# A change to a kernel

A Trainium2 kernel in raw Bass. Each change is traced through the code before it is run; then its result is given, and at the end why.

## The inputs

From the reference program:

~~~python
kernel_name = 'mk_seq_postln_d1_jaxref_r4_906d6c'
~~~

The reference program's inputs, by name, type and shape:

~~~text
L0_attn_x: float32 [8, 512, 256]
L0_attn_W_in: float32 [256, 768]
L0_attn_b_in: float32 [768]
L0_attn_short_w: float32 [768, 3]
L0_attn_short_b: float32 [768]
L0_attn_W1: float32 [3, 64]
L0_attn_b1: float32 [64]
L0_attn_f1: float32 [64]
L0_attn_W2: float32 [64, 64]
L0_attn_b2: float32 [64]
L0_attn_f2: float32 [64]
L0_attn_W3: float32 [64, 256]
L0_attn_b3: float32 [256]
L0_attn_filter_bias: float32 [256]
L0_attn_W_out: float32 [256, 256]
L0_attn_b_out: float32 [256]
L0_ffn_gate_w: float32 [16, 256]
L0_ffn_w1: float32 [16, 128, 256]
L0_ffn_w3: float32 [16, 128, 256]
L0_ffn_w2: float32 [16, 256, 128]
L0_ffn_sw1: float32 [128, 256]
L0_ffn_sw3: float32 [128, 256]
L0_ffn_sw2: float32 [256, 128]
~~~

## The kernel

This version passes the check below. Parts that the changes do not touch are left out, as marked.

~~~python
from contextlib import ExitStack
import numpy as np
import concourse.bass as bass
from concourse import mybir
F32 = mybir.dt.float32
F32R = mybir.dt.float32r
I32 = mybir.dt.int32
U32 = mybir.dt.uint32
ALU = mybir.AluOpType
ACT = mybir.ActivationFunctionType
AXX = mybir.AxisListType.X
P = 128
B, L, D = 8, 512, 256
TT = L // P
DC = D // P
UC = 3 * DC
NF = L // 2 // P
HF = 64
E, TOPK, HID = 16, 4, 128
PARTS = TOPK + 1
NTOK = B * L
ROW = D + 2
UNROLL = 8
AT_H, AT_A, AT_Y = 2, 4, 5
PAIRS = UNROLL // 2
RING = 2 * UNROLL
# ... lines 27 to 33 left out
TFULL = (CUTS[0] * L * TOPK - E * (P - 1)) // P // UNROLL
GTILE = [CUTS[1] * L * TOPK // P // UNROLL * UNROLL]
GTILE.append(NTILE - GTILE[0])
SPARE = NTILE - B * L * TOPK // P
REGION = B * L + P
NROWS = E * REGION + SPARE * P
SEG = NCLASS * E
W13, W2 = E * DC * 2 * HID, E * D
# ... lines 42 to 47 stand in the diff
PI2_HI, PI2_MID, PI2_LO = 6.28125, 0.0019350051879882812, 3.019916050561733e-07
PI_MAX = 3.1415925
def shape_constants():
# ... lines 51 to 83 left out
def after(eng, sem, value):
    if not isinstance(value, int) or value > 0:
        eng.wait_ge(sem, value)
# ... lines 87 to 90 left out
def build(nc, io, out):
    ctx = ExitStack()
    with ctx:
        def sb(name, shape, dt=F32):
            return ctx.enter_context(nc.sbuf_tensor(name, shape, dt))
        def sem(name):
            return ctx.enter_context(nc.semaphore(name))
        rows_d = nc.dram_tensor("expert_rows", [NROWS, ROW], F32, kind="Internal").ap()
        parts_d = nc.dram_tensor("token_parts", [NTOK * PARTS + NPAD, D], F32, kind="Internal").ap()
        w_out = sb("w_out", [P, DC, D])
# ... lines 101 to 106 stand in the diff
        fpar = sb("fpar", [HF, 4])
        bout = sb("bout", [P, D])
        ident = sb("ident", [P, P])
# ... lines 110 to 113 left out
        dest = sb("dest", [P, TT * TOPK], I32)
# ... lines 115 to 131 left out
        row = sb("row", [P, TT, TOPK, ROW])
        x1T = sb("x1T", [P, DC, L])
# ... lines 134 to 146 left out
        aT = sb("aT", [P, L])
# ... lines 148 to 168 left out
        tab_row = bout[0:1, 0:NTILE].bitcast(I32)
        tab_e = sb("tab_e", [1, 2 * AT_Y + NTILE + 2 * UNROLL], I32)
        pad_row = sb("pad_row", [1, E], I32)
# ... lines 172 to 180 stand in the diff
            w_in_lo = ab_("w_in_lo", [P, DC, 3 * D], F32R)
            xT_hi = ab_("xT_hi", [P, DC, L], F32R)
            xT = as_read("xT", [P, DC, L])
            xT_lo = ab_("xT_lo", [P, DC, L], F32R)
            spec = ab_("spec", [P, NF, 2, 2 * D])
            even = ab_("even", [P, NF, 2 * D])
            V = ab_("V", [P, 2, 2 * D])
            x1c = ab_("x1c", [P, DC, L])
            vc = ab_("vc", [P, DC, L])
            zt = ab_("zt", [P, TT, D])
            prodA = ab_("prodA", [P, 2, 2 * D])
            prodB = ab_("prodB", [P, 2, 2 * D])
            x0 = [ab_(f"x0_{q}", [P, DC, L]) for q in range(2)]
            Y = ab_("Y", [P, NF, 2, 2 * D])
            mats = ab_("mats", [P, TT + 2 * NF, L])
            fwd, inv = mats[:, 0:TT, :], mats[:, TT:, :]
            yx = ab_("yx", [P, DC, L])
        w13_lo = sb("w13_lo", [P, W13], F32R)
# ... lines 199 to 206 stand in the diff
        taT_hi = sb("taT_hi", [P, 2, 2, P], F32R)
        taT_lo = sb("taT_lo", [P, 2, 2, P], F32R)
        row_last = sb("row_last", [P, TT, TOPK, ROW])
        later = row_last[:, :, :, :].rearrange("p t k r -> p (t k r)")
        ob = [later[:, 0:TT * D].rearrange("p (t d) -> p t d", d=D), xtok[:, :, :]]
# ... lines 212 to 218 stand in the diff
                             "ld_ffn", "ld_moe", "ld_route", "ld_dump"))
        ld_xT, ld_xhi, pool_xlo = sem("ld_xT"), sem("ld_xhi"), sem("pool_xlo")
        first_hi, first_lo = sem("first_hi"), sem("first_lo")
        ld_xtok = sem("ld_xtok")
        ln_bn, ln_mv, ln_var, ln_sd, ln_rstd, ln_nmr = (
            sem(n) for n in ("ln_bn", "ln_mv", "ln_var", "ln_sd", "ln_rstd", "ln_nmr"))
        k_mm, k_arg, k_sin, k_filt, k_fwd, k_even, k_sum, zeroed = (
            sem(n) for n in ("k_mm", "k_arg", "k_sin", "k_filt", "k_fwd", "k_even", "k_sum", "zeroed"))
        pe_u, pe_fwd, pe_y, pe_x1T, pe_gate, pe_h, pe_zT, pe_o, pe_sh, pe_rank = (
            sem(n) for n in ("pe_u", "pe_fwd", "pe_y", "pe_x1T", "pe_gate", "pe_h", "pe_zT", "pe_o",
                             "pe_sh", "pe_rank"))
        act_u, act_s, act_even, act_x1T, act_exp, act_silu, act_zT, act_x1, act_row = (
            sem(n) for n in ("act_u", "act_s", "act_even", "act_x1T", "act_exp", "act_silu", "act_zT", "act_x1", "act_row"))
        dve_V, dve_mul, dve_prod, dve_Y, dve_conv, dve_z, dve_y, dve_lg, dve_aT, dve_top, dve_r, dve_acc, dve_slot, dve_row = (
            sem(n) for n in ("dve_V", "dve_mul", "dve_prod", "dve_Y", "dve_conv", "dve_z", "dve_y", "dve_lg", "dve_aT", "dve_top",
                             "dve_r", "dve_acc", "dve_slot", "dve_row"))
        pool_xb, pool_conv, pool_seen, dve_seen = (sem(n) for n in ("pool_xb", "pool_conv", "pool_seen", "dve_seen"))
        act_tap = sem("act_tap")
        scattered = sem("scattered")
        stored = [sem(f"stored{q}") for q in range(2)]
        cut_made, tabled, padded, tab_made, tab_ready = sem("cut_made"), sem("tabled"), sem("padded"), sem("tab_made"), sem("tab_ready")
        ld_xt = [sem(f"ld_xt{q}") for q in range(RING)]
        t_xT, t_h, t_aT, t_y = (sem(n) for n in ("t_xT", "t_h", "t_aT", "t_y"))
# ... lines 242 to 248 stand in the diff
        end_mv, end_var, end_root, end_nmr = (sem(n) for n in ("end_mv", "end_var", "end_root", "end_nmr"))
        end_ld = [sem(f"end_ld{t}") for t in range(TT)]
        pe_sum, act_sum = sem("pe_sum"), sem("act_sum")
        ARG_N, TOP_N, SLOT_N = 7, 2 * TT + 4, 5
        TAB_AT = ((0, 3, 7, 11), (17, 22, 26, 30))
        ZEROED = 8 + UC
        BATCH_ROWS = 16 * TT * TOPK
# ... lines 256 to 288 left out
        def has_next(i):
            return not (isinstance(i, int) and i >= B - 1)
        def two_next(i):
            return not (isinstance(i, int) and i >= B - 2)
        def is_end(i):
            return isinstance(i, int) and i == B - 1
        def has_this(i):
            return not (isinstance(i, int) and i == B)
        def x1_bank(i, c):
            return c if is_end(i) else 6 + c
# ... lines 299 to 305 stand in the diff
                    turn(g, j, q, h, *b)
                    if b:
                        last(*b, 2 * j)
# ... lines 309 to 340 left out
        def _(sp):
# ... lines 342 to 371 left out
            def body(i, q, h):
# ... lines 373 to 376 left out
                if isinstance(i, int) and i == LAST_B + 1:
# ... lines 378 to 381 left out
                    for n in range(NPART):
                        sp.dma_start(w13_lo[:, n * PART:(n + 1) * PART].bitcast(F32).rearrange("p (e c n) -> p e c n", e=k, c=DC),
                                     io["w13"][n * k:(n + 1) * k].rearrange("e (c p) n -> p e c n", p=P)).then_inc(ld_w13[n], 16)
                    sp.wait_ge(pe_fwd, 2 * NF * B)
                    sp.wait_ge(dve_Y, 2 * NF * B)
                    sp.dma_start(w2_lo[:, :].bitcast(F32).rearrange("p (e d) -> p e d", e=E),
                                 io["w2"].rearrange("e h d -> h e d")).then_inc(ld_w2, 16)
                    table_row(0)
                if has_next(i):
                    sp.wait_ge(dve_r, 2 * (i + 1))
# ... lines 392 to 396 left out
            sp.wait_ge(scattered, BATCH_ROWS * CUTS[0])
            sp.wait_ge(tab_ready, 32)
            sp.wait_ge(dve_r, 2 * B)
            first_row, pad_at, calls = [], [], []
            def turn(g, j, q, h, *b):
                if not back(g, j, q, h, 0):
                    return
                if j == 0:
                    if isinstance(g, int) and g == TFULL:
                        sp.wait_ge(scattered, BATCH_ROWS * B)
                        sp.wait_ge(padded, 16 * E)
                        sp.wait_ge(tab_ready, 64)
                    calls.append(g)
                    first_row[:] = load_several(sp, tab_row[0:1, bass.ds(g * UNROLL, UNROLL)], UNROLL,
                                                f"row{len(calls)}", NROWS - P)
                after(sp, t_a, 2 * (g * PAIRS + j + 1) - RING)
                for u in (2 * j, 2 * j + 1):
                    sp.dma_start(xt[:, q * UNROLL + u, :], rows_d[bass.ds(first_row[u], P), :]).then_inc(ld_xt[q * UNROLL + u], 16)
                if isinstance(g, int) and 3 <= g < 3 + SPREAD:
# ... lines 416 to 459 left out
        def _(pool):
# ... lines 461 to 485 left out
            def body(i, q, h):
                if is0(i):
                    pool.dma_start(w13_hi[:, :].rearrange("p (e c n) -> p e c n", e=E, c=DC),
                                   io["w13"].rearrange("e (c p) n -> p e c n", p=P)).then_inc(ld_moe, 16)
                    pool.dma_start(w2_hi[:, :].rearrange("p (e d) -> p e d", e=E),
                                   io["w2"].rearrange("e h d -> h e d")).then_inc(ld_moe, 16)
# ... lines 492 to 499 left out
                if not is0(i):
                    pool.wait_ge(dve_slot, SLOT_N * i)
                    pool.wait_ge(dve_row, 3 * i)
                    late = isinstance(i, int) and i >= B - 1
# ... lines 504 to 506 left out
                    for n in range(TT * TOPK):
                        if late and n % TOPK == 0:
                            pool.wait_ge(act_row, TT * (i - 1) + n // TOPK + 1)
                        scatter(n, 1 - q, row_of(i - 1))
            def scatter(n, q, src):
                pool.indirect_dma_start(
                    out=rows_d, out_offset=bass.IndirectOffsetOnAxis(ap=slot[q][:, n:n + 1], axis=0),
                    in_=src[:, n // TOPK, n % TOPK, :], in_offset=None).then_inc(scattered, 16)
            batches(pool, body, 3, B - 3)
            def turn(g, j, q, h, *b):
                pair = back(g, j, q, h, AT_Y)
                if pair:
                    _, v, q_, _, k = pair
                    pool.wait_ge(t_goes, k + 1)
                    pool.wait_ge(t_yc, k + 1)
# ... lines 522 to 544 left out
        def _(pe_e):
            te_ = nc.tensor
            def forward(f, src, done, i=0):
                for s in range(2):
# ... lines 549 to 551 left out
                    for part in range(2):
                        for t in range(2):
                            mm = te_.matmul(ps[:, part * D:(part + 1) * D],
# ... lines 555 to 557 left out
            def project_u(i, pieces=range(UC)):
                for n in pieces:
# ... lines 560 to 570 left out
                    for c in range(DC):
                        for part, (w, x) in enumerate(((w_in_hi, xT_hi), (w_in_lo, xT_hi), (w_in_hi, xT_lo))):
                            mm = te_.matmul(bank[n % 2][:, :], w[:, c, m * P:(m + 1) * P], x[:, c, :],
                                            start=(c == 0 and part == 0), stop=(c == DC - 1 and part == 2))
                    mm.then_inc(pe_u, 1)
            def first_piece(m):
                for part, (w, x) in enumerate(((w_in_hi, xT_hi), (w_in_lo, xT_hi), (w_in_hi, xT_lo))):
                    pe_e.wait_ge(first_lo if part else first_hi, (2 + DC, DC, DC + 1)[part])
                    for c in range(DC):
                        mm = te_.matmul(bank[0][:, :], w[:, c, m * P:(m + 1) * P], x[:, c, :],
                                        start=(c + part == 0), stop=(c == DC - 1 and part == 2))
                mm.then_inc(pe_u, 1)
            def transpose_z(i):
# ... lines 584 to 587 left out
                for t in range(TT):
                    at = t // 2 + (t % 2) * 2 * P
                    for c in range(DC):
                        mm = te_.transpose(bank[zT_bank(i) + t // 2][:, (t % 2) * D + c * P:(t % 2) * D + (c + 1) * P],
# ... lines 592 to 594 left out
            def project_out(i):
                pe_e.wait_ge(dve_y, DC * (i + 1))
                for t in range(TT):
                    for c in range(DC):
                        mm = te_.matmul(bank[4 + t // 2][:, (t % 2) * D:(t % 2 + 1) * D],
# ... lines 600 to 608 left out
            te_.matmul(bank[5][0:HF, :], fw2, h1T, start=True, stop=True).then_inc(k_mm, 1)
# ... lines 610 to 613 left out
            for t in range(TT):
                at = t // 2 + (t % 2) * 2 * P
                mm = te_.matmul(bank[2 + t // 2][:, (t % 2) * D:(t % 2 + 1) * D], h2T[:, at:at + 2 * P - 1:2],
                                fw3, start=True, stop=True)
                if t % 2:
                    mm.then_inc(k_mm, 1)
# ... lines 620 to 630 left out
            def body(i, q, h):
                if has_this(i):
                    pe_e.wait_ge(act_zT, 2 * (i + 1))
                    after(pe_e, dve_aT, i - 1)
                    for f in range(NF):
                        if is0(i):
                            pe_e.wait_ge(k_sum, 2 * (f + 1))
# ... lines 638 to 643 stand in the diff
                        gates(i)
                if has_this(i):
                    after(pe_e, dve_r, 2 * i)
                    for f in range(NF):
                        pe_e.wait_ge(dve_Y, 2 * (NF * i + f + 1))
                        for c in range(DC):
                            for s in range(2):
                                for part in range(2):
                                    mm = te_.matmul(bank[4 + c][:, s * 2 * P:(s + 1) * 2 * P],
                                                    Y[:, f, s, part * D + c * P:part * D + (c + 1) * P],
                                                    inv[:, part * NF + f, s * 2 * P:(s + 1) * 2 * P],
                                                    start=(f + s + part == 0), stop=(f == NF - 1 and s + part == 2))
                            if f == NF - 1:
                                mm.then_inc(pe_y, 1)
                if is_end(i):
                    ranks(i, 6)
                    project_out(i)
# ... lines 661 to 669 stand in the diff
                if has_next(i):
                    transpose_z(i + 1)
                if has_this(i) and not is_end(i):
                    project_out(i)
# ... lines 674 to 679 stand in the diff
                    pe_e.wait_ge(dve_acc, 2 * (i - 1))
                elif has_this(i):
                    pe_e.wait_ge(dve_V, 2 * NF * (i + 1))
                else:
                    pe_e.wait_ge(dve_slot, SLOT_N * (i - 1))
                for c in range(DC):
                    for t in range(TT):
                        mm = te_.transpose(bank[x1_bank(i, c)][:, t * P:(t + 1) * P],
                                           x1[1 - q][:, t, c * P:(c + 1) * P], ident[:, :])
                    mm.then_inc(pe_x1T, 1)
            def gates(i, to=0):
                pe_e.wait_ge(act_x1T, 2 * i)
                if has_next(i):
                    pe_e.wait_ge(act_u, UC * (i + 2))
                    after(pe_e, dve_acc, 2 * (i - 1))
                for t in range(TT):
                    for c in range(DC):
                        mm = te_.matmul(bank[to][:, t * E:(t + 1) * E], x1T[:, c, t * P:(t + 1) * P],
                                        gate[:, c, :], start=(c == 0), stop=(c == DC - 1))
                mm.then_inc(pe_gate, 1)
# ... lines 700 to 713 stand in the diff
            def ranks(i, to):
                pe_e.wait_ge(dve_top, TOP_N * i)
                if has_next(i):
                    pe_e.wait_ge(act_zT, 2 * (i + 2))
                for s in range(TT + 1):
                    at = TT - s
                    mm = te_.matmul(bank[to][:, 0:(TT + 1) * E], (ones if s else tri)[:, :],
                                    maskp[:, at:at + TT + 1, :].rearrange("p t e -> p (t e)"),
                                    start=(s == 0), stop=(s == TT))
                mm.then_inc(pe_rank, 1)
# ... lines 724 to 730 stand in the diff
                te_.matmul(ps, x_hi, w_lo, start=False, stop=False)
                return te_.matmul(ps, x_lo, w_hi, start=False, stop=last)
            expert, calls, summed = [], [], []
            def load_experts(g):
                calls.append(g)
                n = 2 * (PAIRS - AT_H + AT_Y)
                expert[:] = load_several(pe_e, tab_e[0:1, bass.ds(g * UNROLL, n)], n, f"expert{len(calls)}", E - 1)
            def turn(g, j, q, h, *b):
# ... lines 739 to 741 left out
                if pair:
                    _, v, _, _, k = pair
                    if isinstance(k, int) and k == 0:
                        pe_e.wait_ge(dve_slot, SLOT_N * B)
# ... lines 746 to 748 left out
                    for a in range(2):
                        mm = te_.transpose(bank[4 + v % 2][:, a * P:(a + 1) * P], ta[:, v % 2, a, :], ident[:, :])
                    mm.then_inc(t_aT, 1)
                pair = back(g, j, q, h, AT_H)
# ... lines 753 to 760 stand in the diff
                        for c in range(DC):
                            at = bass.ds(e * (DC * 2 * HID) + c * 2 * HID, 2 * HID)
                            mm = products((w13_hi[:, at], w13_lo[:, at]),
# ... lines 764 to 774 stand in the diff
                        for c in range(DC):
                            mm = te_.transpose(bank[j % 2][:, (a * DC + c) * P:(a * DC + c + 1) * P], xt[:, at, c * P:(c + 1) * P],
                                               ident[:, :])
                    mm.then_inc(t_xT, 1)
                pair = back(g, j, q, h, AT_Y)
                if pair:
                    _, v, _, _, k = pair
                    if isinstance(k, int) and k == 0:
                        pe_e.wait_ge(dve_acc, 2 * B)
                    pe_e.wait_ge(t_alo, k + 1)
                    for a in range(2):
                        at = bass.ds(expert[2 * j + a] * D, D)
                        mm = products((w2_hi[:, at], w2_lo[:, at]), (taT_hi[:, v % 2, a, :], taT_lo[:, v % 2, a, :]),
                                      bank[6 + v % 2][:, a * D:(a + 1) * D], True, True)
                    mm.then_inc(t_y, 1)
# ... lines 790 to 792 left out
            def sum_one(b, t):
# ... lines 794 to 802 left out
                for k in range(PARTS):
                    mm = te_.matmul(bank[4 + t // 2][:, 0:D], ident[:, :], part[k], start=(k == 0), stop=(k == PARTS - 1))
# ... lines 805 to 814 left out
        def _(act):
            sc = nc.scalar
# ... lines 817 to 829 left out
            def short_conv(i, q):
                def first_tap(n):
# ... lines 832 to 840 left out
                    sc.activation(dst, up[n][:, 0:L], ACT.Identity, bias=s_b[:, m:m + 1],
                                  scale=tap(0, m)).then_inc(act_s, 1)
# ... lines 843 to 863 left out
            def store_acc(i, q):
                act.wait_ge(dve_acc, 2 * (i + 1))
                sc.dma_start(parts_d[bass.ds(i * L * PARTS, L * PARTS), :].rearrange("(t p k) d -> p t k d", p=P, k=PARTS)[:, :, TOPK, :],
                             acc[:, :, :]).then_inc(stored[q], 16)
            def copy_zT(i):
                after(act, pe_fwd, 2 * NF * i)
                for h in range(2):
                    act.wait_ge(pe_zT, 2 * i + h + 1)
                    sc.copy(zt[:, 2 * h:2 * h + 2, :].rearrange("p t d -> p (t d)"), bank[zT_bank(i) + h][:, :]).then_inc(act_zT, 1)
            def copy_even(n, f, src, done):
                act.wait_ge(src, 2 * (NF * n + f) + 1)
                after(act, dve_V, 2 * (NF * (n - 1) + f + 1))
                sc.copy(even[:, f, :], bank[SUMS[f][0]][:, :]).then_inc(done, 1)
# ... lines 877 to 881 left out
            def body(i, q, h):
                if has_this(i):
                    copy_even(i, 0, pe_fwd, act_even)
                if not is0(i):
                    act.wait_ge(ln_nmr, i)
                    after(act, dve_acc, 2 * (i - 2))
                    for t in range(TT):
                        sc.activation(x1[1 - q][:, t, :], r[:, t, :], ACT.Identity, bias=nmr[:, t:t + 1],
                                      scale=rstd[:, t:t + 1]).then_inc(act_x1, 1)
                if has_this(i):
                    copy_even(i, 1, pe_fwd, act_even)
                if has_this(i) and not (is0(i) or is1(i)):
# ... lines 894 to 920 stand in the diff
                    fill_rows(i - 1, 1 - q)
# ... lines 922 to 936 stand in the diff
            def turn(g, j, q, h, *b):
                pair = back(g, j, q, h, AT_A)
                if pair:
                    _, v, _, _, k = pair
                    act.wait_ge(t_aT, k + 1)
                    sc.copy(taT_hi[:, v % 2, :, :].rearrange("p a t -> p (a t)"), bank[4 + v % 2][:, 0:2 * P]).then_inc(t_ahi, 1)
                pair = back(g, j, q, h, AT_H)
                if pair:
                    _, v, _, _, k = pair
                    act.wait_ge(t_h, k + 1)
                    sc.activation(tsl[:, v % 2, :, :], bank[2 + v % 2][:, :].rearrange("p (a n) -> p a n", a=2)[:, :, 0:HID],
                                  ACT.Silu).then_inc(t_sl, 1)
                if b and j == 1:
                    copy_sum(b[0], b[1], 1)
                pair = back(g, j, q, h, 0)
                if pair:
# ... lines 953 to 958 stand in the diff
                    sc.copy(goes[:, at:at + 2], xt[:, at:at + 2, D + 1].bitcast(I32)).then_inc(t_goes, 1)
                pair = back(g, j, q, h, AT_Y)
                if pair:
                    g_, v, _, _, k = pair
                    act.wait_ge(t_y, k + 1)
                    for u in (2 * v, 2 * v + 1):
                        after(act, res_out[u], 16 * g_)
                    sc.copy(ty[:, 2 * v:2 * v + 2, :].rearrange("p a d -> p (a d)"), bank[6 + v % 2][:, :]).then_inc(t_yc, 1)
            def copy_sum(b, q, t):
                act.wait_ge(pe_sum, pe_sums(b, t))
                sc.copy(s1[q][:, t, :], bank[4 + t // 2][:, 0:D]).then_inc(act_sum, 1)
            def finish(b, q, h, half):
# ... lines 971 to 973 left out
                for t in range(half * END_HALF, (half + 1) * END_HALF):
                    sc.activation(ob[q][:, t, :], s1[q][:, t, :], ACT.Identity, bias=nmr[:, t:t + 1],
                                  scale=rstd[:, t:t + 1]).then_inc(act_x1, 1)
            def store(b, q):
                act.wait_ge(act_x1, TT * (B + b + 1))
                sc.dma_start(out[bass.ds(b, 1)].rearrange("o (t p) d -> p (o t) d", p=P), ob[q]).then_inc(stored[q], 16)
# ... lines 980 to 988 left out
            def end():
# ... lines 990 to 997 left out
                for n in range(END_HALF):
                    sc.activation(ob[q][:, n, :], s1[q][:, n, :], ACT.Identity, bias=nmr[:, n:n + 1],
                                  scale=rstd[:, n:n + 1]).then_inc(act_x1, 1)
# ... lines 1001 to 1004 left out
                sc.activation(ob[q][:, t, :], s1[q][:, t, :], ACT.Identity, bias=nmr[:, t:t + 1],
                              scale=rstd[:, t:t + 1]).then_inc(act_x1, 1)
            tiles(act, turn, 2, None, last, end)
        @block.vector
        def _(dve):
# ... lines 1010 to 1097 left out
            def product(i, f):
# ... lines 1099 to 1108 left out
                ve.tensor_tensor(split(prodB[:, :, :]), split(V[:, :, :]), split(spec[:, f, :, :])[:, :, ::-1, :],
                                 ALU.mult).then_inc(dve_mul, 1)
# ... lines 1111 to 1118 left out
            def body(i, q, h):
# ... lines 1120 to 1128 left out
                if is_end(i):
                    top(i)
                if has_this(i):
                    after(dve, pe_o, 2 * i)
                    for c in range(DC):
                        dve.wait_ge(pe_y, DC * i + c + 1)
                        dve.wait_ge(pool_conv, 2 * DC * (i + 1))
                        ve.scalar_tensor_tensor(yx[:, c, :].rearrange("p (m s) -> p m s", s=2),
                                                bank[4 + c][:, :].rearrange("p (s m) -> p m s", s=2), f_bias[:, c:c + 1],
                                                x0[q][:, c, :].rearrange("p (m s) -> p m s", s=2),
# ... lines 1139 to 1168 stand in the diff
                    top(i)
                    gated(i)
                residual(i)
                if not is0(i):
                    add_shared(i, q, h)
                norm_scales(i)
                if not is0(i):
                    slots(i, q, h, 6)
                    end_rows(i - 1)
            def low13(n):
                if n % (PART // LOW) == 0:
                    dve.wait_ge(ld_w13[n // (PART // LOW)], 16)
                at = slice(n * LOW, (n + 1) * LOW)
                ve.tensor_tensor(w13_lo[:, at], w13_lo[:, at].bitcast(F32), w13_hi[:, at].bitcast(F32),
                                 ALU.subtract).then_inc(lo_made, 1)
            def low2(n):
                if n == 0:
                    dve.wait_ge(ld_w2, 16)
                at = slice(n * LOW, (n + 1) * LOW)
                ve.tensor_tensor(w2_lo[:, at], w2_lo[:, at].bitcast(F32), w2_hi[:, at].bitcast(F32),
                                 ALU.subtract).then_inc(lo_made, 1)
            def logits(i, at=0):
                lgt = bank[at][:, 0:TT * E].rearrange("p (t e) -> p t e", e=E)
                dve.wait_ge(pe_gate, i)
                ve.tensor_reduce(out=lmax[:, :], in_=lgt, axis=AXX, op=ALU.max).then_inc(dve_lg, 1)
                dve.wait_ge(dve_lg, 2 * i - 1)
                ve.tensor_tensor(lg[:, :, :], lgt, lmax[:, :].unsqueeze(2).broadcast_to([P, TT, E]),
                                 ALU.subtract).then_inc(dve_lg, 1)
            def top(i):
                n0 = TOP_N * (i - 1)
                dve.wait_ge(act_exp, i)
                dve.sem_inc(dve_seen, 1)
                for t in range(TT):
                    ve.max(m8[:, t, :], ex[:, t, :]).then_inc(dve_top, 1)
                dve.wait_ge(dve_top, n0 + TT)
                ve.tensor_reduce(out=den[:, :], in_=m8[:, :, 0:TOPK], axis=AXX, op=ALU.add).then_inc(dve_top, 1)
                for t in range(TT):
                    ve.max_index(i8[:, t, :], m8[:, t, :], ex[:, t, :]).then_inc(dve_top, 1)
                dve.wait_ge(dve_top, n0 + 2 * TT + 1)
                ve.reciprocal(rden[:, :], den[:, :]).then_inc(dve_top, 1)
                ve.tensor_tensor(onehot[:, :, :, :],
                                 eidx[:, :].unsqueeze(1).unsqueeze(1).broadcast_to([P, TT, TOPK, E]),
                                 i8[:, :, 0:TOPK].unsqueeze(3).broadcast_to([P, TT, TOPK, E]),
                                 ALU.is_equal).then_inc(dve_top, 1)
                dve.wait_ge(dve_top, n0 + 2 * TT + 3)
                after(dve, pe_rank, i - 1)
                ve.tensor_reduce(out=maskp[:, TT:2 * TT, :], in_=onehot[:, :, :, :].rearrange("p t k e -> p t e k"),
# ... lines 1216 to 1222 stand in the diff
                    dve.wait_ge(pe_sh, 2 * (i - 1) + a + 1)
                    ve.tensor_tensor(acc[:, 2 * a:2 * a + 2, :], bank[at + a][:, :].rearrange("p (t d) -> p t d", d=D),
                                     x1[1 - q][:, 2 * a:2 * a + 2, :], ALU.add).then_inc(dve_acc, 1)
            def slots(i, q, h, at):
                n0 = SLOT_N * (i - 1)
                rank = bank[at][:, 0:(TT + 1) * E].rearrange("p (t e) -> p t e", e=E)
                dve.wait_ge(pe_rank, i)
                ve.tensor_tensor(slot_e[:, :, :], rank[:, 0:TT, :], base[:, :].unsqueeze(1).broadcast_to([P, TT, E]),
                                 ALU.add).then_inc(dve_slot, 1)
                dve.wait_ge(dve_slot, n0 + 1)
                ve.tensor_tensor(base[:, :], base[:, :], rank[:, TT, :], ALU.add).then_inc(dve_slot, 1)
                ve.tensor_tensor(onehot[:, :, :, :], onehot[:, :, :, :],
                                 slot_e[:, :, :].unsqueeze(2).broadcast_to([P, TT, TOPK, E]), ALU.mult).then_inc(dve_slot, 1)
                dve.wait_ge(dve_slot, n0 + 3)
                ve.tensor_reduce(out=slot_f[:, :], in_=onehot[:, :, :, :].rearrange("p t k e -> p (t k) e"),
                                 axis=AXX, op=ALU.add).then_inc(dve_slot, 1)
                dve.wait_ge(dve_slot, n0 + 4)
                ve.tensor_copy(slot[1 - q][:, :], slot_f[:, :]).then_inc(dve_slot, 1)
                if not isinstance(i, int) and q == 0:
                    ve.tensor_copy(cuts[:, 0:2, :], cuts[:, 2:3, :].broadcast_to([P, 2, E])).then_inc(cut_made, 1)
                    dve.wait_ge(cut_made, 2 * h - 3)
                    dve.wait_ge(dve_slot, n0 + 2)
# ... lines 1245 to 1247 left out
            def residual(i):
                after(dve, act_x1, TT * i)
                dve.wait_ge(pool_xb, i + 1)
                for a in range(2):
                    dve.wait_ge(pe_o, 2 * i + a + 1)
                    ve.tensor_tensor(r[:, 2 * a:2 * a + 2, :].rearrange("p t d -> p (t d)"), bank[4 + a][:, :],
                                     xtok[:, 2 * a:2 * a + 2, :].rearrange("p t d -> p (t d)"), ALU.add).then_inc(dve_r, 1)
                dve.wait_ge(dve_r, 2 * (i + 1))
                for t in range(TT):
                    norm_stats(r, t)
# ... lines 1258 to 1264 stand in the diff
                               ).then_inc(dve_row, 1)
                dve.wait_ge(dve_row, 3 * i + 2)
                ve.tensor_scalar(dest[:, :], dest[:, :], L * PARTS, None, ALU.add).then_inc(dve_row, 1)
# ... lines 1268 to 1304 left out
            def turn(g, j, q, h, *b):
# ... lines 1306 to 1315 left out
                if pair:
                    _, v, q_, _, k = pair
                    dve.wait_ge(t_sl, k + 1)
                    for a in range(2):
                        ve.scalar_tensor_tensor(ta[:, v % 2, a, :], bank[2 + v % 2][:, (2 * a + 1) * HID:(2 * a + 2) * HID],
                                                xt[:, q_ * UNROLL + 2 * v + a, D:D + 1], tsl[:, v % 2, a, :],
                                                ALU.mult, ALU.mult).then_inc(t_a, 1)
                pair = back(g, j, q, h, 0)
                if pair:
                    _, v, _, _, k = pair
                    dve.wait_ge(t_xhi, k + 1)
# ... lines 1327 to 1332 stand in the diff
                else:
                    dve.wait_ge(ld_last[t], 16 * (b + 1))
                dve.wait_ge(act_x1, TT * (B + b - 1))
                n = dve_adds(b, t)
                dst, src = s1[q][:, t, :], yb_end[t] if is_last(b) else yb[t]
                fifth = acc[:, t, :] if is_last(b) else src[:, TOPK * D:PARTS * D]
                ve.tensor_tensor(src[:, 0:2 * D], src[:, 0:2 * D], src[:, 2 * D:4 * D], ALU.add).then_inc(f_add, 1)
                dve.wait_ge(f_add, n + 1)
                ve.tensor_tensor(dst, src[:, 0:D], src[:, D:2 * D], ALU.add).then_inc(f_add, 1)
# ... lines 1342 to 1348 left out
            def norm_end(b):
                dve.wait_ge(f_root, b + 1)
                ve.scalar_tensor_tensor(nmr[:, :], msum[:, :], -0.5, rstd[:, :], ALU.mult, ALU.mult).then_inc(ln_nmr, 1)
            def half_var(half):
# ... lines 1353 to 1359 left out
                ve.tensor_tensor(mdiff[:, at], mdiff[:, at], mdiff[:, at], ALU.mult).then_inc(end_mv, 1)
# ... lines 1361 to 1429 left out
~~~

## The check

Each version is built for the chip and then run in the instruction-level simulator with its race detector on. The run must end, and the outputs must be finite and agree with the reference within bounds. A version can fail by a data race, a semaphore race, a deadlock, NaN or inf, wrong values, a read of memory that it has not written, or a refusal by the build. The simulator fills memory that was never written with NaN and refuses most reads of bytes that still belong to an earlier tile. The race detector takes semaphore waits and drains, with what follows from them, as order. Queue order serves between TensorE's matmuls and transposes, except in the row-tile case below; on another engine it does not order a compute instruction's write after an earlier compute instruction's read, whatever the distance. It also counts as data races, when nothing orders them, two engines on one PSUM bank and 32-partition quadrant, reads included; two matmuls from different row tiles of one tiling mode into one bank and quadrant; and two Pool instructions in which different Q7 cores both read or both write the same 16 partitions, the cores being counted from each operand's start partition. A wait on an engine's compute instruction covers its earlier compute instructions. Most reads of SBUF or PSUM bytes last written under another tensor's name are refused, padding included.

## Change 1, to the kernel above

~~~diff
--- before.py
+++ after.py
@@ -42,6 +42,9 @@
 NPART = 4
 PART = W13 // NPART
 LOW = 1024
+PIECE = 512
+LOW_BANKS = (0, 1, 5, 4, 5, 0, 1, 4)
+LOW_PE = W13 - len(LOW_BANKS) * PIECE
 NPAD = (E + SPARE) * P
 EPS = 1e-5
 ROUND = 1.5 * 2.0 ** 23
@@ -101,6 +104,10 @@
         gate = sb("gate", [P, DC, E])
         sw13 = sb("sw13", [P, DC, 2 * HID])
         sw2 = sb("sw2", [P, D])
+        def as_read(name, shape, dt=F32):
+            with nc.sbuf_tensor(name, shape, dt) as place:
+                return place
+        end_parts = as_read("end_parts", [P, TT * TOPK * D])
         w13_hi = sb("w13_hi", [P, W13], F32R)
         w2_hi = sb("w2_hi", [P, W2], F32R)
         chan = sb("chan", [P, 5 * UC + DC])
@@ -172,9 +179,6 @@
         with ExitStack() as half:
             def ab_(name, shape, dt=F32):
                 return half.enter_context(nc.sbuf_tensor(name, shape, dt))
-            def as_read(name, shape):
-                with nc.sbuf_tensor(name, shape, F32) as place:
-                    return place
             up = [ab_(f"up{q}", [P, L + 2]) for q in range(UC)]
             w_in_hi = ab_("w_in_hi", [P, DC, 3 * D], F32R)
             w_in = as_read("w_in", [P, DC, 3 * D])
@@ -199,8 +203,10 @@
         w2_lo = sb("w2_lo", [P, W2], F32R)
         xt = sb("xt", [P, RING, ROW])
         goes = sb("goes", [P, RING], I32)
+        aT_last = as_read("aT_last", [P, L])
         ty = sb("ty", [P, UNROLL, D])
         ta = sb("ta", [P, 2, 2, HID])
+        minus = as_read("minus", [P, P], F32R)
         tsl = sb("tsl", [P, 2, 2, HID])
         xtT_hi = sb("xtT_hi", [P, 2, 2, DC, P], F32R)
         xtT_lo = sb("xtT_lo", [P, 2, 2, DC, P], F32R)
@@ -212,7 +218,7 @@
         more_parts = later[:, TT * D:(TT + PARTS) * D]
         yb = [early[:, t * PARTS * D:(t + 1) * PARTS * D] for t in range(TT - 1)] + [more_parts]
         s1 = [r, x1[0]]
-        yb_end = [w13_hi[:, t * TOPK * D:(t + 1) * TOPK * D].bitcast(F32) for t in range(TT)]
+        yb_end = [end_parts[:, t * TOPK * D:(t + 1) * TOPK * D] for t in range(TT)]
         bank = [ctx.enter_context(nc.psum_tensor(f"bank{q}", [P, 512], F32)) for q in range(8)]
         ld_net, ld_net2, ld_decay, ld_ident, ld_win, ld_chan, ld_fwd, ld_inv, ld_out, ld_ffn, ld_moe, ld_route, ld_dump = (
             sem(n) for n in ("ld_net", "ld_net2", "ld_decay", "ld_ident", "ld_win", "ld_chan", "ld_fwd", "ld_inv", "ld_out",
@@ -242,7 +248,7 @@
         t_xhi, t_xlo, t_sl, t_a, t_ahi, t_alo, t_yc, t_goes = (
             sem(n) for n in ("t_xhi", "t_xlo", "t_sl", "t_a", "t_ahi", "t_alo", "t_yc", "t_goes"))
         ld_w13 = [sem(f"ld_w13_{n}") for n in range(NPART)]
-        ld_w2, lo_made = sem("ld_w2"), sem("lo_made")
+        ld_w2, lo_made, minus_made, pe_low, act_low = (sem(n) for n in ("ld_w2", "lo_made", "minus_made", "pe_low", "act_low"))
         res_out = [sem(f"res_out{u}") for u in range(UNROLL)]
         ld_last = [sem(f"ld_last{t}") for t in range(TT)]
         f_add, f_root, f_ob, end_stored = (sem(n) for n in ("f_add", "f_root", "f_ob", "end_stored"))
@@ -299,7 +305,15 @@
         def zT_bank(i):
             return 4 if is0(i) else 6
         def row_of(i):
-            return row_last if isinstance(i, int) and i == B - 1 else row
+            return row_last if isinstance(i, int) and i == B - 2 else row
+        def rows_gone(i):
+            return BATCH_ROWS * (B - 2 if is_end(i) else i)
+        def aT_of(i):
+            return aT_last if is_end(i) else aT
+        def h_bank(i):
+            return 6 if is_end(i) else 2
+        def piece(n):
+            return slice(LOW_PE + n * PIECE, LOW_PE + (n + 1) * PIECE)
         def tiles(eng, turn, first, between=None, last=None, end=None):
             def group(g, q, h, *b):
                 for j in range(PAIRS):
@@ -638,6 +652,12 @@
                         forward(f, zt, pe_fwd, i)
                 if has_next(i):
                     project_u(i + 1)
+                if not has_this(i):
+                    pe_e.wait_ge(ld_moe, 32)
+                    pe_e.wait_ge(minus_made, 1)
+                    pe_e.wait_ge(dve_r, 2 * B)
+                    for n in range(3):
+                        low_piece(n)
                 if not is0(i):
                     transpose_x1(i, q)
                     if is_end(i):
@@ -661,9 +681,17 @@
                     shared_in(i)
                 elif not has_this(i):
                     gates(i, 4)
-                    shared_out(i - 1)
                     shared_in(i)
+                    pe_e.wait_ge(act_low, 3)
                     ranks(i, 5)
+                    low_piece(3)
+                    pe_e.wait_ge(dve_slot, SLOT_N * (i - 1) + 2)
+                    low_piece(4)
+                    pe_e.wait_ge(dve_aT, i)
+                    shared_out(i - 1, 6)
+                    for n in range(5, len(LOW_BANKS)):
+                        pe_e.wait_ge(act_low, (1, 2, 4)[n - 5])
+                        low_piece(n)
                 elif not is0(i):
                     gates(i)
                     shared_in(i)
@@ -674,6 +702,11 @@
                 if not is0(i) and has_next(i):
                     shared_out(i)
                     ranks(i, 6)
+            def low_piece(n):
+                at = piece(n)
+                pe_e.wait_ge(ld_w13[at.start // PART], 16)
+                te_.matmul(bank[LOW_BANKS[n]][:, :], ident[:, :], w13_lo[:, at].bitcast(F32), start=True, stop=False)
+                te_.matmul(bank[LOW_BANKS[n]][:, :], minus[:, :], w13_hi[:, at], start=False, stop=True).then_inc(pe_low, 1)
             def transpose_x1(i, q):
                 pe_e.wait_ge(act_x1, TT * i)
                 if is_end(i):
@@ -700,14 +733,14 @@
             def shared_in(i):
                 for n in range(2):
                     for c in range(DC):
-                        mm = te_.matmul(bank[2 + n][:, :], sw13[:, c, n * HID:(n + 1) * HID], x1T[:, c, :],
+                        mm = te_.matmul(bank[h_bank(i - 1) + n][:, :], sw13[:, c, n * HID:(n + 1) * HID], x1T[:, c, :],
                                         start=(c == 0), stop=(c == DC - 1))
                 mm.then_inc(pe_h, 1)
             def shared_out(i, to=0):
                 pe_e.wait_ge(dve_aT, i)
                 pe_e.wait_ge(dve_lg, 2 * i)
                 for t in range(TT):
-                    mm = te_.matmul(bank[to + t // 2][:, (t % 2) * D:(t % 2 + 1) * D], aT[:, t * P:(t + 1) * P],
+                    mm = te_.matmul(bank[to + t // 2][:, (t % 2) * D:(t % 2 + 1) * D], aT_of(i - 1)[:, t * P:(t + 1) * P],
                                     sw2[:, :], start=True, stop=True)
                     if t % 2:
                         mm.then_inc(pe_sh, 1)
@@ -724,7 +757,6 @@
             batches(pe_e, body)
             pe_e.wait_ge(ld_moe, 32)
             pe_e.wait_ge(tab_ready, 32)
-            pe_e.wait_ge(dve_acc, 2 * (B - 1))
             def products(parts, x, ps, first, last):
                 (x_hi, x_lo), (w_hi, w_lo) = x, parts
                 te_.matmul(ps, x_hi, w_hi, start=first, stop=False)
@@ -753,8 +785,8 @@
                 if pair:
                     _, v, _, _, k = pair
                     if isinstance(k, int) and k == 0:
-                        shared_out(B, 6)
-                        pe_e.wait_ge(lo_made, (W13 + W2) // LOW)
+                        pe_e.wait_ge(lo_made, (LOW_PE + W2) // LOW)
+                        pe_e.wait_ge(act_low, len(LOW_BANKS))
                     pe_e.wait_ge(t_xlo, k + 1)
                     for a in range(2):
                         e = expert[2 * (j - AT_H + AT_Y) + a]
@@ -764,11 +796,16 @@
                                           (xtT_hi[:, v % 2, a, c, :], xtT_lo[:, v % 2, a, c, :]),
                                           bank[2 + v % 2][:, a * 2 * HID:(a + 1) * 2 * HID], c == 0, c == DC - 1)
                     mm.then_inc(t_h, 1)
+                    if isinstance(k, int) and k == 0:
+                        pe_e.wait_ge(dve_acc, 2 * (B - 1))
+                        shared_out(B, 6)
                 if b and j == 1:
                     pe_e.wait_ge(t_alo, back(g, j, q, h, AT_Y)[4] + 1)
                     sum_one(b[0], 1)
                 pair = back(g, j, q, h, 0)
                 if pair:
+                    if isinstance(g, int) and g == 0 and j < 2:
+                        pe_e.wait_ge(act_low, 6 + j)
                     for a in range(2):
                         at = q * UNROLL + 2 * j + a
                         pe_e.wait_ge(ld_xt[at], 16 * (h + 1))
@@ -894,27 +931,28 @@
                     store_acc(i - 2, q)
                 if has_next(i):
                     short_conv(i + 1, 1 - q)
-                if not has_this(i):
-                    fill_rows(i - 2, q, range(1, 2))
                 if not is0(i):
                     for c in range(DC):
                         act.wait_ge(pe_x1T, 2 * (i - 1) + c + 1)
                         sc.copy(x1T[:, c, :], bank[x1_bank(i, c)][:, :]).then_inc(act_x1T, 1)
                 if not has_this(i):
-                    silu(i - 2)
-                    fill_rows(i - 2, q, range(2, 3))
+                    copy_low(range(3))
                 if has_next(i):
                     x0_taps(i + 1)
                 if not is0(i):
                     act.wait_ge(dve_lg, 2 * i)
                     sc.activation(ex[:, :, :], lg[:, :, :], ACT.Exp).then_inc(act_exp, 1)
+                if is_end(i):
+                    fill_rows(i - 1, 1 - q)
+                    act.wait_ge(dve_y, DC * B)
+                    sc.activation(minus[:, :], ident[:, :], ACT.Identity, scale=-1.0).then_inc(minus_made, 1)
                 if not has_this(i):
-                    fill_rows(i - 2, q, range(3, TT))
-                    fill_rows(i - 1, 1 - q)
+                    silu(i - 2)
                 if not is0(i) and not is_end(i):
                     silu(i - 1)
                 if not has_this(i):
-                    store_acc(i - 2, q)
+                    fill_rows(i - 1, 1 - q)
+                    copy_low(range(3, len(LOW_BANKS)))
                 if has_next(i):
                     copy_zT(i + 1)
                 if not is0(i) and has_next(i):
@@ -922,15 +960,18 @@
                 if has_this(i):
                     act.wait_ge(ln_var, i + 1)
                     sc.activation(sd[:, :], var[:, :], ACT.Sqrt).then_inc(ln_sd, 1)
-                if is_end(i):
-                    fill_rows(i - 1, 1 - q, range(1))
             def silu(i):
                 act.wait_ge(pe_h, i + 1)
-                after(act, pe_sh, 2 * i)
-                sc.activation(aT[:, :], bank[2][:, :], ACT.Silu).then_inc(act_silu, 1)
+                if not is_end(i):
+                    after(act, pe_sh, 2 * i)
+                sc.activation(aT_of(i)[:, :], bank[h_bank(i)][:, :], ACT.Silu).then_inc(act_silu, 1)
+            def copy_low(pieces):
+                for n in pieces:
+                    act.wait_ge(pe_low, n + 1)
+                    sc.copy(w13_lo[:, piece(n)], bank[LOW_BANKS[n]][:, :]).then_inc(act_low, 1)
             def fill_rows(i, q, ts=range(TT)):
                 if row_of(i) is row:
-                    after(act, scattered, BATCH_ROWS * i)
+                    after(act, scattered, rows_gone(i))
                 for t in ts:
                     sc.copy(row_of(i)[:, t, :, 0:D], x1[q][:, t:t + 1, :].broadcast_to([P, TOPK, D])).then_inc(act_row, 1)
             batches(act, body)
@@ -953,6 +994,8 @@
                     g_, v, _, _, k = pair
                     act.wait_ge(t_xT, k + 1)
                     sc.copy(xtT_hi[:, v % 2, :, :, :].rearrange("p a c t -> p (a c t)"), bank[v % 2][:, :]).then_inc(t_xhi, 1)
+                    if isinstance(k, int) and k == 1:
+                        store_acc(B - 2, (B - 2) % 2)
                     for u in (2 * v, 2 * v + 1):
                         after(act, res_out[u], 16 * (g_ - 1))
                     at = q * UNROLL + 2 * v
@@ -1139,30 +1182,26 @@
                                                 ALU.add, ALU.mult).then_inc(dve_y, 1)
                 if is_end(i):
                     slots(i, q, h, 6)
+                    end_rows(i - 1)
                     residual(i)
-                    end_rows(i - 1)
                     norm_scales(i)
                     dve.wait_ge(cut_made, 5)
                     table(0)
                     dve.wait_ge(ld_moe, 32)
                     low13(0)
-                    low13(1)
                     return
                 if not has_this(i):
+                    logits(i, 4)
+                    low13(1)
+                    top(i)
                     gated(i - 1)
-                    low13(2)
-                    logits(i, 4)
-                    low13(3)
-                    top(i)
-                    add_shared(i - 1, 1 - q, h - 1 if q == 0 else h)
                     slots(i, q, h, 5)
                     end_rows(i - 1)
-                    for n in range(4, W13 // LOW):
+                    gated(i)
+                    for n in range(2, LOW_PE // LOW):
                         low13(n)
-                    gated(i)
                     for n in range(W2 // LOW):
                         low2(n)
-                    add_shared(i, q, h, 6)
                     return
                 if not is0(i):
                     logits(i)
@@ -1216,7 +1255,7 @@
                                  axis=AXX, op=ALU.add).then_inc(dve_top, 1)
             def gated(i):
                 dve.wait_ge(act_silu, i)
-                ve.tensor_tensor(aT[:, :], bank[3][:, :], aT[:, :], ALU.mult).then_inc(dve_aT, 1)
+                ve.tensor_tensor(aT_of(i - 1)[:, :], bank[h_bank(i - 1) + 1][:, :], aT_of(i - 1)[:, :], ALU.mult).then_inc(dve_aT, 1)
             def add_shared(i, q, h, at=0):
                 after(dve, stored[q], 16 * h)
                 for a in range(2):
@@ -1258,7 +1297,7 @@
                 norm_var(i)
             def end_rows(i):
                 if row_of(i) is row:
-                    after(dve, scattered, BATCH_ROWS * i)
+                    after(dve, scattered, rows_gone(i))
                 ve.tensor_tensor(row_of(i)[:, :, :, D], m8[:, :, 0:TOPK], rden[:, :].unsqueeze(2).broadcast_to([P, TT, TOPK]),
                                  ALU.mult).then_inc(dve_row, 1)
                 ve.tensor_copy(row_of(i)[:, :, :, D + 1].bitcast(I32), dest[:, :].rearrange("p (t k) -> p t k", k=TOPK)
@@ -1327,6 +1366,9 @@
                     ve.tensor_tensor(xtT_lo[:, v % 2, :, :, :].rearrange("p a c t -> p (a c t)"), bank[v % 2][:, :],
                                      xtT_hi[:, v % 2, :, :, :].rearrange("p a c t -> p (a c t)").bitcast(F32), ALU.subtract
                                      ).then_inc(t_xlo, 1)
+                    if isinstance(k, int) and k in (0, 2):
+                        b = B - 1 + k // 2
+                        add_shared(b, b % 2, b // 2, 6)
             def sum_parts(b, q, t):
                 if is_last(b):
                     dve.wait_ge(end_ld[t], 16)
~~~

### Trace

1. Hunks in order.
- Constants: PIECE 512, LOW_BANKS, LOW_PE = 8192 - 4096 = 4096.
- `as_read` moves out; `end_parts` lies over `w13_hi`.
- `aT_last` lies over `ty`, and `minus` over `tsl`. `yb_end` takes its slices from `end_parts`.
- New semaphores `minus_made`, `pe_low`, `act_low`.
- `row_of` gives `row_last` to batch B-2 = 6 instead of 7. `rows_gone`, `aT_of`, `h_bank` and `piece` are new.
- PE: `low_piece` on banks 0,1,5,4,5,0,1,4; `shared_out(B, 6)` moves behind the first expert products; the wait on `dve_acc` moves.
- ACT: i=7 fills the rows of batch 6 and makes `minus`; i=8 runs `copy_low`, `silu(6)`, `silu(7)` and `fill_rows(7)`; `store_acc(6)` moves into the tiles.
- DVE: `end_rows` goes before `residual` at i=7; low13 shrinks to four parts; both last `add_shared` calls move into `turn`.

2. Counts of the low parts. Pieces start at 4096 + 512n, so `at.start // PART` is 2 for n=0..3 and 3 for n=4..7. low13(0..3) covers 0..4095 and waits for `ld_w13[0]` and `ld_w13[1]`. `lo_made` reaches 4 + 4 = 8 and the wait asks for (4096 + 4096) // 1024 = 8. `act_low` reaches 3 + 5 = 8, the length of LOW_BANKS. The counts agree.

3. Is a piece legal? One bank holds 512 fp32, the output of one matmul. The first matmul is fp32 with `ident`, the second F32R with `minus`, both into one group (start, then stop). `minus` is written by ACT as F32R and `minus_made` is waited for. ACT writes `w13_lo[:, piece(n)]` only after `pe_low` n+1, so the PE read of those bytes is complete. Nothing fails here.

4. The overlaid areas need byte addresses, counted from the start of the `half` stack, which is also the start of `w13_lo`. Both lists are printed whole.
- Half side: six `up` of 2056 end at 12336; `w_in_hi` 18480; `w_in_lo` 24624; `xT_hi` 28720; `xT_lo` 32816; `spec` 41008; `even` 45104; `V` 49200; `x1c` 53296; `vc` 57392; `zt` 61488; `prodA` 65584; `prodB` 69680; `x0_0` 73776; `x0_1` 77872; `Y` 86064; `mats` 102448; `yx` 106544.
- Tile side: `w13_lo` ends at 32768; `w2_lo` 49152; `xt` 65664; `goes` 65728; `ty` 73920; `ta` 75968; `tsl` 78016; `xtT_hi` 82112; `xtT_lo` 86208; `taT_hi` 88256; `taT_lo` 90304; `row_last` 106816.
Padding of the small `up` tensors would move the half side by some 150 bytes only.

5. `minus` occupies 75968..76480, inside `x0_1`. Its last reader is the DVE instruction that makes `yx` at i=7, and `act.wait_ge(dve_y, DC * B)` = 16 stands right before the write. That line closes it. `aT_last` (65728..67776) lies in `prodB`; `silu(7)` waits for `pe_h` 8, which follows x1 of batch 7, whose norm on DVE follows its use of `prodB`. Later `ty` is written after `t_y`, which PE posts after `shared_out(B, 6)`. This too holds.

6. `row_last` covers 90304..106816: the end of `fwd` (86064..94256), all of `inv` (94256..102448) and all of `yx` (102448..106544). Formerly `row_last` belonged to batch 7 and was filled at i=8. Now `row_of(6)` is `row_last`, and ACT at i=7 executes:
`if is_end(i): fill_rows(i - 1, 1 - q)`, then only afterwards `act.wait_ge(dve_y, DC * B)`.
Does anything order this fill after PE's reads of `inv` for batch 7?

7. In `fill_rows`, the wait on `scattered` applies only when `row_of(i) is row`, so it is skipped. The waits met earlier by ACT at i=7 are `pe_fwd` (29, and the f=1 value), `dve_V` 26 and 28 of batch 6, `ln_nmr` 7, `dve_acc` for older batches, `pe_x1T` up to 14, and `dve_lg` 14 before the Exp. PE at i=7 runs forward, `transpose_x1(7)` and `gates(7)`, and only then the inverse matmuls reading `inv[:, part * NF + f, ...]`. So `pe_x1T` 14 and `pe_gate` 7 both come before those reads.

8. Could `dve_lg` 14 carry the order through DVE? Some DVE lines at i=7 are left out. The printed ones show `top(i)`, which waits for `act_exp` 7, ahead of `dve.wait_ge(pe_y, DC * i + c + 1)`. The Exp waits for `dve_lg` 14, so that increment comes before this wait. No printed wait of ACT stands for the finished inverse matmuls, and the added one on `dve_y` comes after the fill. ACT's copy for t=1 writes from 90304 + 4128 = 94432, within `inv`, while PE may be reading it. For t=3 it writes from 102688, within `yx`, which DVE then writes and `project_out` reads. Nothing orders those either.

9. DVE has the same trouble. At i=7 it runs `slots(i, q, h, 6)`, then `end_rows(i - 1)`, then `residual(i)`. `slots` waits for `pe_rank` 7, and PE issues `ranks(i, 6)` before `project_out(i)`. So `inv` reads are covered, but `project_out` reads of `yx` are not: `pe_o` 15 and 16 are awaited only in `residual`. Row r of `row_last` has its column D at 90304 + 1032r + 1024; r=12 gives 103712, inside `yx`. This is a second unordered write.

10. Remaining places. `end_parts` over `w13_hi` is read by DVE under its own name after `end_ld`; the SP lines that load it are left out, so nothing is concluded. PSUM at i=8: piece 3 (bank 4) follows `act_low` 3 and `ranks(i, 5)`, whose `dve_top` wait puts `logits(8)` on bank 4 behind it. Piece 4 (bank 5) follows `dve_slot` 4·7+... in the form `SLOT_N * 7 + 2`, by which DVE has read both rank parts. Pieces 5, 6, 7 wait for `act_low` 1, 2, 4, the copies that empty banks 0, 1, 4. In the tiles, `act_low` 6 and 7 free banks 0 and 1. `shared_out(B, 6)` on banks 6 and 7 waits for `dve_acc` 14, by which `add_shared` of batch 6 has drained them. No further fault appears.

11. Ranking. The fill of `row_last` over live `inv` and `yx` is missing an order on every schedule, and the race detector goes by waits, not by luck in timing. The `end_rows` write over `yx` comes later. Actual overwriting could also show as a refused read under another name, but the unordered pair is the more direct finding. The forecast is a data race in SBUF at i=7.

Verdict before the run: it fails with a data race (chance of passing: 7 in 100).

### Result

The version read memory that it had not written, or went out of bounds.

~~~text
RuntimeError: Attempt to read data for sbuf tensor mats (id: 82) accessed memory that's potentially conflicting with
  - row_last (line 98, 
~~~

## Trying a fix

Steps 6 to 9 found it: `mats` (id 82) in the message is the tensor being read, `row_last` the early writer. Both writers must follow `pe_o` 16. The exemption from `scattered` in `fill_rows` and `end_rows` likewise unorders batch 6's scatters and `slot[1]`'s reuse.

~~~diff
--- before.py
+++ after.py
@@ -944,5 +944,4 @@
                     sc.activation(ex[:, :, :], lg[:, :, :], ACT.Exp).then_inc(act_exp, 1)
                 if is_end(i):
-                    fill_rows(i - 1, 1 - q)
                     act.wait_ge(dve_y, DC * B)
                     sc.activation(minus[:, :], ident[:, :], ACT.Identity, scale=-1.0).then_inc(minus_made, 1)
@@ -961,4 +960,6 @@
                     act.wait_ge(ln_var, i + 1)
                     sc.activation(sd[:, :], var[:, :], ACT.Sqrt).then_inc(ln_sd, 1)
+                if is_end(i):
+                    fill_rows(i - 1, 1 - q)
             def silu(i):
                 act.wait_ge(pe_h, i + 1)
@@ -971,6 +972,5 @@
                     sc.copy(w13_lo[:, piece(n)], bank[LOW_BANKS[n]][:, :]).then_inc(act_low, 1)
             def fill_rows(i, q, ts=range(TT)):
-                if row_of(i) is row:
-                    after(act, scattered, rows_gone(i))
+                after(act, scattered, rows_gone(i))
                 for t in ts:
                     sc.copy(row_of(i)[:, t, :, 0:D], x1[q][:, t:t + 1, :].broadcast_to([P, TOPK, D])).then_inc(act_row, 1)
@@ -1183,6 +1183,6 @@
                 if is_end(i):
                     slots(i, q, h, 6)
+                    residual(i)
                     end_rows(i - 1)
-                    residual(i)
                     norm_scales(i)
                     dve.wait_ge(cut_made, 5)
@@ -1297,6 +1297,5 @@
                 norm_var(i)
             def end_rows(i):
-                if row_of(i) is row:
-                    after(dve, scattered, rows_gone(i))
+                after(dve, scattered, rows_gone(i))
                 ve.tensor_tensor(row_of(i)[:, :, :, D], m8[:, :, 0:TOPK], rden[:, :].unsqueeze(2).broadcast_to([P, TT, TOPK]),
                                  ALU.mult).then_inc(dve_row, 1)
~~~

`residual(7)` waits for `pe_o` 16, and `ln_var` 8 carries that to ACT, so both writes follow the reads of `inv` and `yx`. Waiting for `BATCH_ROWS * 6` orders batch 6's scatters behind the counted ones. These positions existed before the change, so a deadlock is unlikely and `act_row` keeps its counts. The left-out loads over `w13_hi` and the reused PSUM banks remain the main risk. Chance of passing: 77 in 100.

The patched version passed the check.

The run confirms the patch as a whole, in the simulator and not on a chip. It cures the fault: both writers of `row_last` now follow `project_out(7)`. Given up is the overlap of batch 6's fill with the inverse and output projections. The restored `scattered` waits were not tested alone. That batch 6's scatters were unordered is partly a guess, since Pool lines 504 to 506 are left out. "These positions existed before the change" holds for the fill of t=0; t=1..3 stood at i=8.

## Why change 1 failed

The rule comes from the stated check: most reads of bytes last written under another tensor's name are refused. The forward matmuls of batch 7 precede `transpose_x1(7)`, whose `pe_x1T` 14 ACT awaits before the fill, so the inverse matmuls are left as readers.

Before the change, `row_last` was filled at i=8, behind `ln_nmr` 8 and so behind `project_out(7)`.

A run on a chip could go wrong too: the Trainium skill's overview calls unsynchronised access to the same memory a real hazard, and here row data can replace the inverse matrix.

The trace in hindsight. Steps 6 to 8 found the cause; step 11 chose the wrong class. It said a refused read was possible but "the unordered pair is the more direct finding". The fill can run ahead of the inverse matmuls, and the check refuses most reads of bytes last written under another name, so a refusal could come first. The schedule was not weighed.

Step 10's "`dve_slot` 4·7" has the wrong factor: `SLOT_N` is 5, so the wait asks for 5·7 + 2 = 37; what it concludes from that wait stands. Step 9's second write is put back behind `residual` in the patched version; no run showed it as a separate fault.

Step 10's "No further fault appears" missed `scattered`. Batch 6's scatters still raise it, while `rows_gone(7)` asks for 256·6 = 1536 to show that batches 0 to 5 are gone, so batch 6 can likely fill that count. Also, `end_rows(6)` lost its wait, and `slots` at i=8 rewrites `slot[1]`, which batch 5's scatters read. In the patched version ACT waits for that count before it fills batch 6's rows. Pool's late waits on `act_row` then put batch 6's scatters behind the counted increments, and DVE waits again in `end_rows(6)`. Neither fault was shown by a run.

To carry over. When a buffer laid over other tensors is filled earlier than before, list every later reader of the bytes below it and find the wait before the first write. If such a reader can run after the write, weigh a refused read under the old name before a data race.
